# A change to a kernel

A Trainium2 kernel in raw Bass. Each change is traced through the code before it is run; then its result is given, and at the end why.

## The inputs

The reference program's inputs, by name, type and shape:

~~~text
L0_attn_x: float32 [1, 4096, 256]
L0_attn_Wq: float32 [256, 256]
L0_attn_bq: float32 [256]
L0_attn_Wk: float32 [256, 256]
L0_attn_bk: float32 [256]
L0_attn_Wv: float32 [256, 256]
L0_attn_bv: float32 [256]
L0_attn_Wo: float32 [256, 256]
L0_attn_bo: float32 [256]
L0_ffn_w1_w: float32 [1024, 256]
L0_ffn_w1_s: float32 [1024]
L0_ffn_w2_w: float32 [1024, 256]
L0_ffn_w2_s: float32 [1024]
L0_ffn_h1_w: float32 [1024, 1024]
L0_ffn_h1_s: float32 [1024]
L0_ffn_h2_w: float32 [1024, 1024]
L0_ffn_h2_s: float32 [1024]
L0_ffn_w3_w: float32 [256, 1024]
L0_ffn_w3_s: float32 [256]
~~~

## The kernel

This version passes the check below. Parts that the changes do not touch are left out, as marked.

~~~python
import concourse.bass as bass
from concourse import mybir
from contextlib import ExitStack
import numpy as np
F32 = mybir.dt.float32
F32R = mybir.dt.float32r
BF16 = mybir.dt.bfloat16
ACT = mybir.ActivationFunctionType
ALU = mybir.AluOpType
AX = mybir.AxisListType
P = 128
T = 4096
D = 256
DH = D // P
HEADS = 16
HD = D // HEADS
CH = 512
NCH = T // CH
TPC = CH // P
NT = T // P
QUAD = 4
NQUAD = HEADS // QUAD
F = 1024
FK = F // P
VW = HD + 1
VROW = HEADS * VW + (32 - VW)
PARTS = 3
TERMS = [(0, 0), (0, 1), (1, 0), (1, 1), (0, 2), (2, 0)]
SROWS = HD * len(TERMS)
TURN = -1
TURN_LAG = 4
SLACK = 28 * CH
FIRST_EARLY = 3
FIRST_AHEAD = 4
RING_R = 4
RING_K = 3
RING_P = 4
MASKED = -1e30
EPS = 1e-5
def project(nc, block, keep, io, qp_d, kp_d, v_d, front):
    PAIRS = 2
    NU = PAIRS * NCH
    BUFS = 3
    SLOTS = 3
    with ExitStack() as ctx:
        def sb(name, shape, dt=F32):
            return ctx.enter_context(nc.sbuf_tensor("pr_" + name, shape, dt))
        def sem(name):
            return keep.enter_context(nc.semaphore("pr_" + name))
        w = [sb(f"w{a}", [P, DH, D]) for a in "qkv"]
        bias = sb("bias", [P, 2 * PAIRS])
        bv = sb("bv", [P, D])
        xt = sb("xt", [P, BUFS, DH, CH])
        cos = sb("cos", [P, BUFS, CH])
        sin = sb("sin", [P, BUFS, CH])
        lin = sb("lin", [P, 2, 2, CH])
        t1 = sb("t1", [P, 2, 2, CH])
        t2 = sb("t2", [P, 2, CH])
        full = sb("full", [P, 2, 2, CH])
        rest = sb("rest", [P, 2, 2, CH])
        parts = sb("parts", [P, SLOTS, PARTS, 2, CH], BF16)
        vals = sb("vals", [P, 2, 2, HEADS, VW])
        main_ps = [ctx.enter_context(nc.psum_tensor(f"pr_main{i}", [P, CH], F32)) for i in range(4)]
        v_ps = [ctx.enter_context(nc.psum_tensor(f"pr_v{i}", [P, 2, D], F32)) for i in range(2)]
        w_loaded = [sem(f"w{a}_loaded") for a in "qkv"]
        bias_loaded = sem("bias_loaded")
        bv_loaded = sem("bv_loaded")
        bias_ready = sem("bias_ready")
        x_loaded = [sem(f"x_loaded{u}") for u in range(BUFS)]
        cos_loaded = [sem(f"cos_loaded{u}") for u in range(BUFS)]
        sin_loaded = [sem(f"sin_loaded{u}") for u in range(BUFS)]
        v_ones = sem("v_ones")
        main_ready = sem("main_ready")
        lin_ready = sem("lin_ready")
        t1_ready = sem("t1_ready")
        t2_ready = sem("t2_ready")
        full_ready = sem("full_ready")
        hi_ready = sem("hi_ready")
        rest_ready = sem("rest_ready")
        mid_ready = sem("mid_ready")
        parts_ready = sem("parts_ready")
        parts_stored = [sem(f"parts_stored{s}") for s in range(SLOTS)]
        v_ready = sem("v_ready")
        v_taken = sem("v_taken")
        v_stored = [sem(f"v_stored{s}") for s in range(2)]
        def load_weight(queue, i, name):
            queue.dma_start(w[i][:, :, :], io[name].rearrange("(c p) o -> p c o", p=P)).then_inc(w_loaded[i], 16)
        def load(queue, n):
            u = n % BUFS
            queue.dma_start(xt[:, u, :, :], io["xT"][n]).then_inc(x_loaded[u], 16)
            queue.dma_start(cos[:, u, :], io["cos"][n]).then_inc(cos_loaded[u], 16)
            queue.dma_start(sin[:, u, :], io["sin"][n]).then_inc(sin_loaded[u], 16)
        @block.tensor
        def _(pe):
            def main(g):
                n, m = divmod(g, PAIRS)
                if m == 0:
                    pe.wait_ge(x_loaded[n % BUFS], 16 * (n // BUFS + 1))
                if n == 0:
                    pe.wait_ge(w_loaded[m], 16)
                for half in range(2):
                    if g >= 2:
                        pe.wait_ge(lin_ready, 2 * (g - 2) + half + 1)
                    bank = main_ps[2 * (g % 2) + half]
                    for c in range(DH):
                        last = nc.tensor.matmul(bank[:, :], w[m][:, c, half * P:(half + 1) * P], xt[:, n % BUFS, c, :],
                                                start=(c == 0), stop=(c == DH - 1))
                    last.then_inc(main_ready, 1)
            def values(n, i):
                if n == 0 and i == 0:
                    pe.wait_ge(w_loaded[2], 16)
                if n > 0:
                    pe.wait_ge(v_taken, 2 * (n - 1) + i + 1)
                for j in range(2):
                    tile = slice((2 * i + j) * P, (2 * i + j + 1) * P)
                    for c in range(DH):
                        last = nc.tensor.matmul(v_ps[i][:, j, :], xt[:, n % BUFS, c, tile], w[2][:, c, :],
                                                start=(c == 0), stop=(c == DH - 1))
                last.then_inc(v_ready, 1)
            for g in range(NU):
                main(g)
                values(*divmod(g, PAIRS))
        @block.scalar
        def _(act):
            def linear(g):
                m = g % PAIRS
                for half in range(2):
                    act.wait_ge(main_ready, 2 * g + half + 1)
                    if g >= 2:
                        act.wait_ge(t1_ready, 2 * (g - 2) + half + 1)
                        act.wait_ge(t2_ready, g - 1)
                    nc.scalar.activation(lin[:, g % 2, half, :], main_ps[2 * (g % 2) + half][:, :], ACT.Identity,
                                         bias=bias[:, 2 * m + half:2 * m + half + 1],
                                         scale=HD ** -0.5 if m == 0 else 1.0).then_inc(lin_ready, 1)
            load_weight(act, 0, "WqT")
            act.dma_start(bias[:, :], io["bias"]).then_inc(bias_loaded, 16)
            act.dma_start(cos[:, 0, :], io["cos"][0]).then_inc(cos_loaded[0], 16)
            act.dma_start(sin[:, 0, :], io["sin"][0]).then_inc(sin_loaded[0], 16)
            for n in range(1, BUFS):
                load(act, n)
            act.wait_ge(bias_ready, 1)
            linear(0)
            for g in range(NU + 1):
                if g + 1 < NU:
                    linear(g + 1)
                if g < NU:
                    act.wait_ge(full_ready, 2 * g + 2)
                    if g >= SLOTS:
                        act.wait_ge(parts_stored[g % SLOTS], 16 * 2 * (g // SLOTS))
                    nc.scalar.activation(parts[:, g % SLOTS, 0, :, :], full[:, g % 2, :, :], ACT.Copy).then_inc(hi_ready, 1)
                if g >= 1:
                    act.wait_ge(rest_ready, g)
                    nc.scalar.activation(parts[:, (g - 1) % SLOTS, 1, :, :], rest[:, (g - 1) % 2, :, :], ACT.Copy
                                         ).then_inc(mid_ready, 1)
                n, m = divmod(g, PAIRS)
                if m == 1 and 1 <= n and n - 1 + BUFS < NCH:
                    act.wait_ge(v_ready, 2 * n)
                    act.wait_ge(t1_ready, 2 * PAIRS * n)
                    act.wait_ge(t2_ready, PAIRS * n)
                    load(act, n - 1 + BUFS)
        @block.gpsimd
        def _(pool):
            nc.gpsimd.memset(vals[:, :, :, :, :], 1.0).then_inc(v_ones, 1)
            nc.gpsimd.memset(front.vq[:, NT * QUAD * VW:], 0.0).then_inc(front.pad_ready, 1)
            for g in range(NU):
                n, m = divmod(g, PAIRS)
                if m == 0:
                    pool.wait_ge(cos_loaded[n % BUFS], 16 * (n // BUFS + 1))
                for half in range(2):
                    pool.wait_ge(lin_ready, 2 * g + half + 1)
                    if g >= 2:
                        pool.wait_ge(full_ready, 2 * (g - 2) + half + 1)
                    nc.gpsimd.tensor_tensor(t1[:, g % 2, half, :], lin[:, g % 2, half, :], cos[:, n % BUFS, :], ALU.mult
                                            ).then_inc(t1_ready, 1)
        @block.vector
        def _(dve):
            dve.wait_ge(bias_loaded, 16)
            nc.vector.tensor_scalar(bias[:, 0:2], bias[:, 0:2], HD ** -0.5, None, ALU.mult).then_inc(bias_ready, 1)
            for g in range(NU + 2):
                n, m = divmod(g, PAIRS)
                if g < NU:
                    if m == 0:
                        dve.wait_ge(sin_loaded[n % BUFS], 16 * (n // BUFS + 1))
                    dve.wait_ge(lin_ready, 2 * g + 2)
                    if g >= 1:
                        dve.wait_ge(full_ready, 2 * g)
                    nc.vector.tensor_tensor(t2[:, :, :], lin[:, g % 2, :, :],
                                            sin[:, n % BUFS, :].unsqueeze(1).broadcast_to([P, 2, CH]), ALU.mult
                                            ).then_inc(t2_ready, 1)
                if 1 <= g <= NU:
                    dve.wait_ge(hi_ready, g)
                    if g >= 3:
                        dve.wait_ge(parts_ready, g - 2)
                    nc.vector.tensor_tensor(rest[:, (g - 1) % 2, :, :], full[:, (g - 1) % 2, :, :], parts[:, (g - 1) % SLOTS, 0, :, :],
                                            ALU.subtract).then_inc(rest_ready, 1)
                if g < NU:
                    dve.wait_ge(t2_ready, g + 1)
                    for half, op in enumerate((ALU.subtract, ALU.add)):
                        dve.wait_ge(t1_ready, 2 * g + half + 1)
                        nc.vector.tensor_tensor(full[:, g % 2, half, :], t1[:, g % 2, half, :], t2[:, 1 - half, :], op
                                                ).then_inc(full_ready, 1)
                if 2 <= g:
                    dve.wait_ge(mid_ready, g - 1)
                    nc.vector.tensor_tensor(parts[:, (g - 2) % SLOTS, 2, :, :], rest[:, (g - 2) % 2, :, :],
                                            parts[:, (g - 2) % SLOTS, 1, :, :], ALU.subtract).then_inc(parts_ready, 1)
                if g < NU:
                    if g == 0:
                        dve.wait_ge(v_ones, 1)
                        dve.wait_ge(bv_loaded, 16)
                    dve.wait_ge(v_ready, g + 1)
                    if n > 0:
                        dve.wait_ge(v_stored[m], 32 * n)
                    for j in range(2):
                        last = nc.vector.tensor_tensor(
                            vals[:, m, j, :, 0:HD], v_ps[m][:, j, :].rearrange("p (h d) -> p h d", d=HD),
                            bv[:, :].rearrange("p (h d) -> p h d", d=HD), ALU.add)
                    last.then_inc(v_taken, 1)
        @block.sync
        def _(sp):
            sp.dma_start(xt[:, 0, :, :], io["xT"][0]).then_inc(x_loaded[0], 16)
            load_weight(sp, 2, "WvT")
            load_weight(sp, 1, "WkT")
            sp.dma_start(bv[:, :], io["bv"].partition_broadcast(P)).then_inc(bv_loaded, 16)
            for dst, src in ((front.ident32, "ident"), (front.mask32, "mask"), (front.causal, "causal")):
                sp.dma_start(dst[:, :], io[src]).then_inc(front.consts_loaded, 16)
            sp.dma_start(front.kst[SROWS:SROWS + PARTS, :, :].rearrange("p h t -> p (h t)").bitcast(F32), io["ones"]).then_inc(front.ones_loaded, 16)
            for g in range(NU):
                n, m = divmod(g, PAIRS)
                early = n - 2
                if 0 <= early < FIRST_EARLY:
                    if m == 0:
                        for slot in range(SLOTS):
                            sp.wait_ge(parts_stored[slot], 16 * 2 * len(range(slot, PAIRS * (early + 1), SLOTS)))
                    front.load_first(sp, qp_d, kp_d, early, range(m, len(TERMS), PAIRS))
                sp.wait_ge(parts_ready, g + 1)
                for half in range(2):
                    sp.dma_start((qp_d, kp_d)[m].rearrange("a (p f) n t -> f p a n t", f=2)[half, :, :, n, :],
                                 parts[:, g % SLOTS, :, half, :]).then_inc(parts_stored[g % SLOTS], 16)
                sp.wait_ge(v_taken, g + 1)
                for j in range(2):
                    sp.dma_start(v_d[:, :, n, 2 * m + j, :].rearrange("q p e -> p q e"),
                                 vals[:, m, j, :, :].rearrange("p (q h) e -> p q (h e)", q=NQUAD)
                                 ).then_inc(v_stored[m], 16)
            for s in range(SLOTS):
                sp.wait_ge(parts_stored[s], 16 * 2 * len(range(s, NU, SLOTS)))
            for i in range(2):
                sp.wait_ge(v_stored[i], 32 * NCH)
    return dict(lin_ready=(lin_ready, 2 * NU), v_taken=(v_taken, 2 * NCH),
                v_stored0=(v_stored[0], 32 * NCH), v_stored1=(v_stored[1], 32 * NCH))
def attend_plan():
    blocks = []
    for quad in range(NQUAD):
        blocks += [(quad, c) for c in (range(NCH) if quad % 2 == 0 else reversed(range(NCH)))]
    units = [(n, i, h, s) for n, (_, c) in enumerate(blocks) for i in range(TPC) for h in range(QUAD) for s in range(c + 1)]
    groups = [(n, j) for n, (_, c) in enumerate(blocks) for j in range(TPC * (c + 1))]
    last_unit = {x[0]: k for k, x in enumerate(units)}
    turn_after = {min(k + TURN_LAG, len(units) - 1): n for n, k in last_unit.items()}
    rows = []
    for k, x in enumerate(units):
        rows.append(x)
        if k in turn_after:
            rows.append((turn_after[k], TURN, 0, 0))
    return blocks, rows, groups
def row_width(c, i, s):
    return CH if s < c else (i + 1) * P
def key_start(c, j):
    return max(0, j * P - c * CH)
def rows_before_keys(blocks, rows, groups):
    turn_at = {n: r for r, (n, i, _, _) in enumerate(rows) if i == TURN}
    size = [QUAD * TPC * (c * CH + (TPC + 1) * P // 2) for _, c in blocks]
    total = sum(size)
    before, r, row_cols, key_cols, start = [], 0, 0, 0, 0
    for n, j in groups:
        c = blocks[n][1]
        for h in range(QUAD):
            if (j, h) == (0, 0):
                start = key_cols
            rise = size[n + 1] if n + 1 < NQUAD * NCH else 0
            lead = size[n] + (key_cols - start) * (rise - size[n]) // size[n]
            if blocks[n][0] not in (0, NQUAD - 1):
                lead = max(size)
            goal = min(total, key_cols + lead + SLACK)
            while r < len(rows) and (row_cols < goal or rows[r][1] == TURN):
                m, i, _, s = rows[r]
                row_cols += 0 if i == TURN else row_width(blocks[m][1], i, s)
                r += 1
            assert r > turn_at[n]
            before.append(r)
            key_cols += CH - key_start(c, j)
    assert r == len(rows)
    return before
def attend(nc, block, keep, io, qp_d, kp_d, v_d, max_d, o_d, front, prep, projected):
    blocks, rows, groups = attend_plan()
    before = rows_before_keys(blocks, rows, groups)
    NB = len(blocks)
    NG = len(groups)
    last_row = {n: r for r, (n, i, _, _) in enumerate(rows) if i != TURN}
    turn_at = {n: r for r, (n, i, _, _) in enumerate(rows) if i == TURN}
    last_group = {n: g for g, (n, _) in enumerate(groups)}
    out_after = {min(g + 1, NG - 1): n for n, g in last_group.items()}
    diagonal_at = [r for r, (n, i, _, s) in enumerate(rows) if i != TURN and s == blocks[n][1]]
    diagonal = {r: k for k, r in enumerate(diagonal_at)}
    MR = PARTS * QUAD * TPC
    PREP_QUAD = NQUAD - 1
    prep_block = blocks.index((PREP_QUAD, NCH - 1))
    rows_done = min(g for g in range(NG) if before[QUAD * g + QUAD - 1] == len(rows))
    with ExitStack() as ctx:
        def sb(name, shape, dt=F32):
            return ctx.enter_context(nc.sbuf_tensor("at_" + name, shape, dt))
        def sem(name):
            return keep.enter_context(nc.semaphore("at_" + name))
        qst = [front.qst, sb("q_stack1", [P, NCH, QUAD, CH], BF16)]
        kst = [front.kst, sb("k_stack1", [P, QUAD, T], BF16)]
        vq = [front.vq, sb("values1", [P, NT * QUAD * VW + 32 - VW])]
        probs = sb("probs", [P, RING_P, QUAD, CH])
        outs = sb("outs", [P, 2, CH])
        ident32, mask32, masked = front.ident32, front.mask32, front.masked
        ident = sb("ident", [P, P], BF16)
        mask = sb("mask", [P, P], BF16)
        causal = front.causal
        segmax = sb("segmax", [P, 2, QUAD * TPC, NCH])
        negmax = sb("negmax", [P, QUAD * TPC])
        maxrest = sb("maxrest", [P, QUAD * TPC])
        maxparts = sb("maxparts", [P, 2, PARTS, QUAD * TPC], BF16)
        maxrows = sb("maxrows", [MR, 2, P], BF16)
        row_ps = [ctx.enter_context(nc.psum_tensor(f"at_row{i}", [P, CH], F32)) for i in range(RING_R)]
        key_ps = [ctx.enter_context(nc.psum_tensor(f"at_key{i}", [P, CH], F32)) for i in range(RING_K)]
        o_ps = ctx.enter_context(nc.psum_tensor("at_o", [P, CH], F32))
        consts_ready = sem("consts_ready")
        pad_ready = sem("pad_ready")
        ones_loaded = [front.ones_loaded, sem("ones_loaded1")]
        first_loaded = front.first_loaded
        stacks_loaded = [sem(f"stacks_loaded{q}") for q in range(NQUAD)]
        values_loaded = [sem(f"values_loaded{q}") for q in range(NQUAD)]
        rows_ready = sem("rows_ready")
        rows_taken = sem("rows_taken")
        split = sem("split")
        maxparts_ready = sem("maxparts_ready")
        max_spilled = sem("max_spilled")
        max_stored = [sem(f"max_stored{i}") for i in range(4)]
        keys_ready = sem("keys_ready")
        probs_ready = sem("probs_ready")
        probs_used = sem("probs_used")
        out_taken = sem("out_taken")
        out_stored = [sem(f"out_stored{i}") for i in range(2)]
        @block.gpsimd
        def _(pool):
            def load(u, quad):
                q_v = qp_d.rearrange("a (q h d) n t -> a q d h n t", q=NQUAD, d=HD)
                k_v = kp_d.rearrange("a (q h d) n t -> a q d h (n t)", q=NQUAD, d=HD)
                start = 6 if quad == 1 else last_group[(quad - 1) * NCH - 1] + 1
                for r, (qa, ka) in enumerate(TERMS):
                    part = slice(r * HD, (r + 1) * HD)
                    for h in range(QUAD):
                        pool.wait_ge(probs_used, start + 7 * (QUAD * r + h) // 2)
                        pool.dma_start(qst[u][part, :, h, :], q_v[qa, quad, :, h]).then_inc(stacks_loaded[quad], 16)
                        pool.dma_start(kst[u][part, h, :], k_v[ka, quad, :, h]).then_inc(stacks_loaded[quad], 16)
            def load_values(u, quad):
                pool.dma_start(vq[u][:, 0:NT * QUAD * VW], v_d[quad].rearrange("p n i e -> p (n i e)")
                               ).then_inc(values_loaded[quad], 16)
            for i in range(2):
                pool.wait_ge(*projected[f"v_stored{i}"])
            load_values(0, 0)
            nc.gpsimd.memset(vq[1][:, NT * QUAD * VW:], 0.0).then_inc(pad_ready, 1)
            for quad in range(1, NQUAD):
                load(quad % 2, quad)
                load_values(quad % 2, quad)
            pool.wait_ge(probs_used, last_group[PREP_QUAD * NCH - 1] + 1)
            prep.fill(pool)
            prep.inverse_root(pool, 0)
        @block.sync
        def _(sp):
            def store_max(n):
                u, c = blocks[n][0] % 2, blocks[n][1]
                sp.wait_ge(rows_taken, turn_at[n] + 1)
                sp.dma_start(max_d[n].rearrange("a (r x) -> (a r) x", x=P), maxrows[:, n % 2, :]).then_inc(max_spilled, 16)
                sp.wait_ge(max_spilled, 16 * (n + 1))
                if n >= 4:
                    sp.wait_ge(max_stored[n % 4], 16 * (n // 4))
                sp.dma_start(qst[u][SROWS:SROWS + PARTS, c, :, :].rearrange("a h t -> a (h t)"), max_d[n]
                             ).then_inc(max_stored[n % 4], 16)
            def store_out(n):
                quad, c = blocks[n]
                sp.wait_ge(out_taken, n + 1)
                for h in range(QUAD):
                    sp.dma_start(o_d[c, :, quad * QUAD + h, :], outs[32 * h:32 * h + VW, n % 2, :]).then_inc(out_stored[n % 2], 16)
            sp.dma_start(kst[1][SROWS:SROWS + PARTS, :, :].rearrange("p h t -> p (h t)").bitcast(F32), io["ones"]).then_inc(ones_loaded[1], 16)
            for c in range(FIRST_EARLY, FIRST_AHEAD):
                front.load_first(sp, qp_d, kp_d, c)
            done = 0
            for g in range(NG):
                for h in range(QUAD):
                    for r in range(done, before[QUAD * g + h]):
                        n, i, _, _ = rows[r]
                        if i == TURN:
                            store_max(n)
                            if n + FIRST_AHEAD < NCH:
                                front.load_first(sp, qp_d, kp_d, n + FIRST_AHEAD)
                    done = before[QUAD * g + h]
                if g in out_after:
                    n = out_after[g]
                    store_out(n)
                    if n == prep_block:
                        prep.load_consts(sp)
                    if n == prep_block + 1:
                        sp.wait_ge(out_stored[prep_block % 2], 16 * QUAD * (prep_block // 2 + 1))
                        prep.load(sp, 0)
                if g == rows_done:
                    prep.spread(sp, 0)
            prep.store_x1(sp, 0)
        @block.tensor
        def _(pe):
            def row_unit(r):
                n, i, h, s = rows[r]
                if r >= RING_R:
                    pe.wait_ge(rows_taken, r - RING_R + 1)
                bank = row_ps[r % RING_R]
                if i == TURN:
                    if n == 0:
                        pe.wait_ge(consts_ready, 2)
                    pe.wait_ge(maxparts_ready, n + 1)
                    nc.tensor.matmul(bank[0:MR, 0:P], maxparts[:, n % 2, :, :].rearrange("p a r -> p (a r)"), ident[:, :],
                                     start=True, stop=True).then_inc(rows_ready, 1)
                    return
                quad, c = blocks[n]
                u = quad % 2
                w = row_width(c, i, s)
                last = nc.tensor.matmul(bank[:, 0:w], qst[u][0:SROWS, c, h, i * P:(i + 1) * P],
                                        kst[u][0:SROWS, h, s * CH:s * CH + w], start=True, stop=True)
                last.then_inc(rows_ready, 1)
            def key_unit(g, h):
                n, j = groups[g]
                quad, c = blocks[n]
                u = quad % 2
                m = QUAD * g + h
                q0 = key_start(c, j)
                if m >= RING_K:
                    pe.wait_ge(probs_ready, m - RING_K + 1)
                bank = key_ps[m % RING_K]
                last = nc.tensor.matmul(bank[:, q0:CH], kst[u][0:SROWS + PARTS, h, j * P:(j + 1) * P],
                                        qst[u][0:SROWS + PARTS, c, h, q0:CH], start=True, stop=(j < TPC * c))
                if j >= TPC * c:
                    last = nc.tensor.matmul(bank[:, q0:q0 + P], ident[:, :], mask[:, :], start=False, stop=True)
                last.then_inc(keys_ready, 1)
            def values(g):
                n, j = groups[g]
                quad, c = blocks[n]
                u = quad % 2
                q0 = key_start(c, j)
                if j == 0 and n > 0:
                    pe.wait_ge(out_taken, n)
                if j == 0 and n % NCH == 0:
                    pe.wait_ge(values_loaded[quad], 16)
                    if quad == 1:
                        pe.wait_ge(pad_ready, 1)
                pe.wait_ge(probs_ready, QUAD * (g + 1))
                for h in range(QUAD):
                    at = j * QUAD * VW + h * VW
                    last = nc.tensor.matmul(o_ps[32 * h:32 * h + 32, q0:CH], vq[u][:, at:at + 32],
                                            probs[:, g % RING_P, h, q0:CH], start=(j == 0), stop=(g == last_group[n]))
                last.then_inc(probs_used, 1)
            pe.wait_ge(*projected["lin_ready"])
            pe.wait_ge(front.pad_ready, 1)
            done = 0
            for g, (n, j) in enumerate(groups):
                for h in range(QUAD):
                    for r in range(done, before[QUAD * g + h]):
                        m, i, head, s = rows[r]
                        if (i, head, s) == (0, 0, 0):
                            quad, c = blocks[m]
                            if quad == 0:
                                pe.wait_ge(first_loaded[c], 12 * 16)
                            elif m % NCH == 0:
                                pe.wait_ge(stacks_loaded[quad], 2 * QUAD * len(TERMS) * 16)
                        row_unit(r)
                    done = before[QUAD * g + h]
                    if (n, j, h) == (0, 0, 0):
                        pe.wait_ge(*projected["v_taken"])
                    if j == 0 and h == 0:
                        if n % NCH == 0 and n < 2 * NCH:
                            pe.wait_ge(ones_loaded[n // NCH], 16)
                        pe.wait_ge(max_stored[n % 4], 16 * (n // 4 + 1))
                    key_unit(g, h)
                if g > 0:
                    values(g - 1)
                i = g - rows_done - 4
                if i == 0:
                    pe.wait_ge(rows_taken, len(rows))
                if 0 <= i < TPC:
                    prep.project(pe, 0, i, row_ps[i // 2])
                if i == 12:
                    prep.turn(pe, 0, row_ps)
            values(NG - 1)
        @block.vector
        def _(dve):
            def segment(r):
                n, i, h, s = rows[r]
                w = row_width(blocks[n][1], i, s)
                dve.wait_ge(rows_ready, r + 1)
                if s == blocks[n][1]:
                    if diagonal[r] >= 2:
                        dve.wait_ge(rows_taken, diagonal_at[diagonal[r] - 2] + 1)
                    nc.vector.tensor_tensor_reduce(out=masked[:, diagonal[r] % 2, 0:w], in0=row_ps[r % RING_R][:, 0:w], in1=causal[:, CH - w:CH],
                                                   scale=1.0, scalar=MASKED, op0=ALU.add, op1=ALU.max,
                                                   accum_out=segmax[:, n % 2, h * TPC + i, s:s + 1]).then_inc(rows_taken, 1)
                    return
                nc.vector.tensor_reduce(segmax[:, n % 2, h * TPC + i, s:s + 1], row_ps[r % RING_R][:, 0:w],
                                        op=ALU.max, axis=AX.X).then_inc(rows_taken, 1)
            def finish(n):
                c = blocks[n][1]
                dve.wait_ge(rows_taken, last_row[n] + 1)
                nc.vector.tensor_reduce(negmax[:, :], segmax[:, n % 2, :, 0:c + 1], op=ALU.max, axis=AX.X, negate=True
                                        ).then_inc(split, 1)
                dve.wait_ge(split, 4 * n + 1)
                nc.vector.tensor_copy(maxparts[:, n % 2, 0, :], negmax[:, :]).then_inc(split, 1)
                dve.wait_ge(split, 4 * n + 2)
                nc.vector.tensor_tensor(maxrest[:, :], negmax[:, :], maxparts[:, n % 2, 0, :], ALU.subtract).then_inc(split, 1)
                dve.wait_ge(split, 4 * n + 3)
                nc.vector.tensor_copy(maxparts[:, n % 2, 1, :], maxrest[:, :]).then_inc(split, 1)
                dve.wait_ge(split, 4 * n + 4)
                nc.vector.tensor_tensor(maxparts[:, n % 2, 2, :], maxrest[:, :], maxparts[:, n % 2, 1, :], ALU.subtract
                                        ).then_inc(maxparts_ready, 1)
            def take_turn(r):
                n = rows[r][0]
                dve.wait_ge(rows_ready, r + 1)
                if n >= 2:
                    dve.wait_ge(max_spilled, 16 * (n - 1))
                nc.vector.tensor_copy(maxrows[:, n % 2, :], row_ps[r % RING_R][0:MR, 0:P]).then_inc(rows_taken, 1)
            dve.wait_ge(front.consts_loaded, 48)
            nc.vector.tensor_copy(ident[:, :], ident32[:, :]).then_inc(consts_ready, 1)
            nc.vector.tensor_copy(mask[:, :], mask32[:, :]).then_inc(consts_ready, 1)
            for r, (n, i, _, _) in enumerate(rows):
                if i == TURN:
                    take_turn(r)
                else:
                    segment(r)
                    if r == last_row[n]:
                        finish(n)
                        if n == NB - 2:
                            prep.invert_den(dve, 0)
            prep.scale(dve, 0)
            dve.wait_ge(prep.filled, 1)
            dve.wait_ge(prep.consts_loaded, prep.CONSTS)
            prep.norm(dve, 0, row_ps)
            for i, (high, low) in enumerate((front.w1, front.w2)):
                dve.wait_ge(prep.w_loaded[i], 16)
                split_weight(dve, high[:, :, :], low[:, :, :], front.w_raw[i][:, :, :], prep.w_split, 2 * i)
                if i == 0:
                    prep.split_x1t(dve, 0, row_ps)
        @block.scalar
        def _(act):
            def take_out(n):
                act.wait_ge(probs_used, last_group[n] + 1)
                if n >= 2:
                    act.wait_ge(out_stored[n % 2], 16 * QUAD * (n // 2))
                nc.scalar.activation(outs[:, n % 2, :], o_ps[:, :], ACT.Copy).then_inc(out_taken, 1)
            for g, (n, j) in enumerate(groups):
                q0 = key_start(blocks[n][1], j)
                if g >= RING_P:
                    act.wait_ge(probs_used, g - RING_P + 1)
                for h in range(QUAD):
                    m = QUAD * g + h
                    act.wait_ge(keys_ready, m + 1)
                    nc.scalar.activation(probs[:, g % RING_P, h, q0:CH], key_ps[m % RING_K][:, q0:CH], ACT.Exp
                                         ).then_inc(probs_ready, 1)
                if g in out_after:
                    take_out(out_after[g])
    return dict(probs_used=(probs_used, NG), probs_ready=(probs_ready, QUAD * NG), out_taken=(out_taken, NB),
                out_stored0=(out_stored[0], 16 * QUAD * (NB // 2)), out_stored1=(out_stored[1], 16 * QUAD * (NB // 2)))
class Front:
    def __init__(self, nc, ctx):
        W = DH * F
        STACK = NCH * QUAD * CH // 2
        VALUES = (NT * QUAD * VW + 32 - VW + 7) // 8 * 8
        X1T = 2 * DH * CH
        SMALL = 2 * P + 4 * FK + D + 64
        base = -(-nc.sbuf_base // 32) * 32
        ctx.enter_context(nc.sbuf_tensor("fr_words", [P, 2 * STACK + VALUES + 2 * X1T + SMALL], F32))
        def place(name, at, shape, dt=F32):
            return nc.alloc_sbuf_tensor_at("fr_" + name, shape, dt, offset=base + 4 * at)
        def sem(name):
            return ctx.enter_context(nc.semaphore("fr_" + name))
        self.qst = place("q_stack", 0, [P, NCH, QUAD, CH], BF16)
        self.kst = place("k_stack", STACK, [P, QUAD, T], BF16)
        self.vq = place("values", 2 * STACK, [P, NT * QUAD * VW + 32 - VW])
        self.w1 = [place(f"w1_{a}", k * W, [P, DH, F], F32R) for k, a in enumerate("hl")]
        self.w2 = [place(f"w2_{a}", (2 + k) * W, [P, DH, F], F32R) for k, a in enumerate("hl")]
# ... lines 588 to 615 left out
        self.consts_loaded = sem("consts_loaded")
        self.pad_ready = sem("pad_ready")
        self.ones_loaded = sem("ones_loaded")
        self.first_loaded = [sem(f"first_loaded{c}") for c in range(NCH)]
# ... lines 620 to 624 left out
    def h2_part(self, b, c):
        return self.h2[:, 4 * b:4 * b + 4, c * P:(c + 1) * P]
    def split_h2(self, nc, dve, m, c, source):
# ... lines 628 to 630 left out
        nc.vector.tensor_tensor(self.h2_part(1, c), src, self.h2_part(0, c).bitcast(F32), ALU.subtract).then_inc(self.h2_ready, 1)
    def load_first(self, queue, qp_d, kp_d, c, terms=range(len(TERMS))):
        q_v = qp_d.rearrange("a (q h d) n t -> a q d n h t", q=NQUAD, d=HD)
        k_v = kp_d.rearrange("a (q h d) n t -> a q d n h t", q=NQUAD, d=HD)
        for r in terms:
            qa, ka = TERMS[r]
            part = slice(r * HD, (r + 1) * HD)
            queue.dma_start(self.qst[part, c, :, :], q_v[qa, 0, :, c]).then_inc(self.first_loaded[c], 16)
            queue.dma_start(self.kst[part, :, c * CH:(c + 1) * CH], k_v[ka, 0, :, c]).then_inc(self.first_loaded[c], 16)
def split_weight(dve, high, low, raw, split, done):
    dve.tensor_copy(high, raw).then_inc(split, 1)
    dve.wait_ge(split, done + 1)
    dve.tensor_tensor(low, raw, high.bitcast(F32), ALU.subtract).then_inc(split, 1)
class Prepare:
    def __init__(self, nc, ctx, io, front, o_d, x1_d, den_d):
        def sem(name):
            return ctx.enter_context(nc.semaphore("pp_" + name))
        self.nc, self.io, self.front = nc, io, front
        self.o_d, self.x1_d, self.den_d = o_d, x1_d, den_d
        self.den = ctx.enter_context(nc.sbuf_tensor("pp_den", [P, 2, HEADS * CH // P], F32))
# ... lines 651 to 671 left out
    def fill(self, pool):
        front = self.front
        self.nc.gpsimd.memset(front.power[:, :], -0.5).then_inc(self.filled, 1)
        pool.wait_ge(self.filled, 1)
    def load_consts(self, queue):
# ... lines 677 to 683 left out
    CONSTS = 16 * 5
    COPIES = P // HEADS
    def load(self, queue, n):
        u, c = n % 2, NCH - 1 - n
        queue.dma_start(self.den[:, u, :], self.o_d[c, HD].rearrange("h (a b) -> (h a) b", b=HEADS * CH // P)
                        ).then_inc(self.den_loaded[u], 16)
        queue.dma_start(self.front.o[:, u, :, :], self.o_d[c, 0:HD].rearrange("(a e) h t -> (e h) a t", a=DH)
                        ).then_inc(self.o_loaded[u], 16)
        queue.dma_start(self.front.x[:, u, :, :], self.io["x"].rearrange("(n i p) d -> n p i d", i=TPC, p=P)[c]
                        ).then_inc(self.x_loaded[u], 16)
# ... lines 694 to 702 left out
    def store_x1(self, queue, n):
        queue.wait_ge(self.x1_ready, TPC * (n + 1))
        queue.dma_start(self.x1_d[n], self.front.x1[:, :, :]).then_inc(self.x1_stored, 16)
    def inverse_root(self, pool, n):
        pool.wait_ge(self.var_ready, n + 1)
        self.nc.gpsimd.tensor_tensor(self.front.rstd[:, :], self.front.var[:, :], self.front.power[:, :], ALU.pow
                                     ).then_inc(self.rstd_ready, 1)
    def project(self, pe, n, i, bank):
# ... lines 711 to 724 left out
    def invert_den(self, dve, n):
        dve.wait_ge(self.den_loaded[n % 2], 16 * (n // 2 + 1))
        self.nc.vector.reciprocal(self.den[:, n % 2, :], self.den[:, n % 2, :]).then_inc(self.den_ready, 1)
# ... lines 728 to 734 left out
    NORM = 4
# ... lines 736 to 772 left out
def widen(nc, block, keep, io, h2_d, front, prep, attended):
    with ExitStack() as ctx:
        def sb(name, shape, dt=F32):
            return ctx.enter_context(nc.sbuf_tensor("wi_" + name, shape, dt))
        def sem(name):
            return keep.enter_context(nc.semaphore("wi_" + name))
# ... lines 779 to 787 left out
        fb = [ctx.enter_context(nc.psum_tensor(f"wi_f{i}", [P, CH], F32)) for i in range(4)]
        pb = [ctx.enter_context(nc.psum_tensor(f"wi_p{i}", [P, CH], F32)) for i in range(2)]
# ... lines 790 to 798 left out
        h2_stored = [sem(f"h2_stored{s}") for s in range(2)]
        @block.gpsimd
        def _(pool):
            for n in range(1, NCH):
                prep.inverse_root(pool, n)
        @block.sync
        def _(sp):
            sp.wait_ge(*attended["probs_used"])
            for i in range(2):
                sp.wait_ge(*attended[f"out_stored{i}"])
            for k in range(FK):
                sp.dma_start(h1w_raw[:, :, k * P:(k + 1) * P],
                             io["h1T"].rearrange("(c p) f -> p c f", p=P)[:, :, k * P:(k + 1) * P]).then_inc(h1w_loaded[k], 16)
                if k == 1:
                    prep.load(sp, 1)
            for n in range(NCH):
                if n + 1 < NCH:
                    prep.spread(sp, n + 1)
                if n + 2 < NCH:
                    prep.load(sp, n + 2)
                if n == NCH - 1:
                    sp.wait_ge(prep.turned, DH * NCH)
                    sp.wait_ge(prep.x1_stored, 16 * NCH)
                    for c in range(FK):
                        sp.dma_start(front.h2w_raw[:, c, :], io["h2T"][c * P:(c + 1) * P, :]).then_inc(front.h2w_loaded, 16)
                    for s in range(2):
                        sp.wait_ge(h2_stored[s], 16 * FK // 2)
                    for b in range(2):
                        sp.dma_start(front.h2f[b][:, :, :], h2_d[0][:, b * FK // 2:(b + 1) * FK // 2, :]).then_inc(front.h2_loaded, 16)
                for k in range(FK):
                    if k == FK - 1 and n + 1 < NCH:
                        prep.store_x1(sp, n + 1)
                    sp.wait_ge(hid_taken, n * FK + k + 1)
                    sp.dma_start(h2_d[n, :, k, :], h2[:, k % 2, :]).then_inc(h2_stored[k % 2], 16)
            for s in range(2):
                sp.wait_ge(h2_stored[s], 16 * NCH * FK // 2)
            sp.wait_ge(prep.x1_stored, 16 * NCH)
        @block.tensor
        def _(pe):
            def product(bank, w, moving, count, cols, made=None, before=0):
                m = 0
                for c in range(count):
                    if made is not None:
                        pe.wait_ge(made, before + c + 1)
                    for a, b in ((0, 0), (0, 1), (1, 0)):
                        last = nc.tensor.matmul(bank[:, :], w[a][:, c, cols], moving(b, c),
                                                start=(m == 0), stop=(m == 3 * count - 1))
                        m += 1
                return last
            pe.wait_ge(prep.w_split, 4)
            for name in ("probs_ready", "out_taken"):
                pe.wait_ge(*attended[name])
            for n in range(NCH):
                x1t = front.x1t[n % 2]
                pe.wait_ge(prep.x1t_ready, DH * (n + 1))
                for k in range(FK):
                    cols = slice(k * P, (k + 1) * P)
                    if k >= 2:
                        pe.wait_ge(pair_taken, n * FK + k - 1)
                    elif n > 0:
                        pe.wait_ge(hid_taken, (n - 1) * FK + 6 + 2 * k)
                    product(fb[2 * (k % 2)], front.w1, lambda b, c: x1t[:, b, c, :], DH, cols)
                    product(fb[2 * (k % 2) + 1], front.w2, lambda b, c: x1t[:, b, c, :], DH, cols).then_inc(pair_ready, 1)
                for k in range(FK):
                    if n + 1 < NCH and k == 4:
                        pe.wait_ge(prep.x1t_ready, DH * (n + 1))
                        for i in range(TPC):
                            prep.project(pe, n + 1, i, pb[i // 2])
                    if n + 1 < NCH and k == 7:
                        prep.turn(pe, n + 1, pb)
                    if n == 0:
                        pe.wait_ge(h1w_split, 2 * (k + 1))
                    if k < 4:
                        pe.wait_ge(pair_taken, n * FK + 7 + k // 2)
                    else:
                        pe.wait_ge(hid_taken, n * FK + k - 3)
                    product(fb[k % 4], h1w, lambda b, c: h1[b][:, c, :], FK, slice(k * P, (k + 1) * P),
                            h1_ready if k == 0 else None, FK * n).then_inc(hid_ready, 1)
        @block.scalar
        def _(act):
            act.wait_ge(prep.consts_loaded, prep.CONSTS)
            for n in range(NCH):
                for k in range(FK):
                    act.wait_ge(pair_ready, n * FK + (k + 1))
                    nc.scalar.activation(silu[:, k % 2, :], fb[2 * (k % 2)][:, :], ACT.Silu, scale=front.s1[:, k:k + 1]
                                         ).then_inc(silu_ready, 1)
                for k in range(FK):
                    act.wait_ge(hid_ready, n * FK + (k + 1))
                    if n * FK + k >= 2:
                        act.wait_ge(h2_stored[k % 2], 16 * (n * FK // 2 + k // 2))
                    nc.scalar.activation(h2[:, k % 2, :], fb[k % 4][:, :], ACT.Gelu, scale=front.hs[:, k:k + 1]
                                         ).then_inc(hid_taken, 1)
        @block.vector
        def _(dve):
            def split_h1w(k):
                cols = slice(k * P, (k + 1) * P)
                dve.wait_ge(h1w_loaded[k], 16)
                split_weight(dve, h1w[0][:, :, cols], h1w[1][:, :, cols], h1w_raw[:, :, cols], h1w_split, 2 * k)
            for n in range(NCH):
                for k in range(FK):
                    if n + 1 < NCH and k == 4:
                        prep.invert_den(dve, n + 1)
                    dve.wait_ge(silu_ready, n * FK + (k + 1))
                    nc.vector.scalar_tensor_tensor(out=gated[:, k % 2, :], in0=fb[2 * (k % 2) + 1][:, :],
                                                   scalar=front.s2[:, k:k + 1], in1=silu[:, k % 2, :],
                                                   op0=ALU.mult, op1=ALU.mult).then_inc(pair_taken, 1)
                    dve.wait_ge(pair_taken, n * FK + (k + 1))
                    nc.vector.tensor_copy(h1[0][:, k, :], gated[:, k % 2, :]).then_inc(h1_high, 1)
                    dve.wait_ge(h1_high, n * FK + (k + 1))
                    nc.vector.tensor_tensor(h1[1][:, k, :], gated[:, k % 2, :], h1[0][:, k, :].bitcast(F32), ALU.subtract
                                            ).then_inc(h1_ready, 1)
                    if n == 0 and k in (3, 5):
                        split_h1w((k - 3) // 2)
                if n == 0:
                    for k in range(2, FK):
                        split_h1w(k)
                if n + 1 < NCH:
                    prep.scale(dve, n + 1)
                    prep.norm(dve, n + 1, pb)
                    prep.split_x1t(dve, n + 1, pb)
                else:
                    dve.wait_ge(pair_ready, NCH * FK)
                    dve.wait_ge(front.h2w_loaded, FK * 16)
                    for c in range(FK):
                        split_weight(dve, front.h2w_high[:, c, :], front.h2w_low[:, c, :], front.h2w_raw[:, c, :],
                                     front.h2w_split, 2 * c)
                    dve.wait_ge(front.h2_loaded, 32)
                    for c in range(FK):
                        dve.wait_ge(hid_ready, n * FK + c + 1)
                        front.split_h2(nc, dve, 0, c, front.h2f)
    return dict(hid_ready=(hid_ready, NCH * FK), hid_taken=(hid_taken, NCH * FK))
def narrow(nc, block, keep, io, x1_d, h2_d, out, front, widened):
    with ExitStack() as ctx:
        def sb(name, shape, dt=F32):
            return ctx.enter_context(nc.sbuf_tensor("na_" + name, shape, dt))
        def sem(name):
            return keep.enter_context(nc.semaphore("na_" + name))
# ... lines 936 to 952 left out
        hb = [ctx.enter_context(nc.psum_tensor(f"na_h{i}", [P, CH], F32)) for i in range(4)]
        yb = [ctx.enter_context(nc.psum_tensor(f"na_y{i}", [P, CH], F32)) for i in range(2)]
# ... lines 955 to 973 left out
        NORM = 3
# ... lines 975 to 980 left out
        def h2_count(m, u):
            return (m + (2 - u)) * 16
        @block.gpsimd
        def _(pool):
            nc.gpsimd.memset(power[:, :], -0.5).then_inc(power_ready, 1)
            pool.wait_ge(power_ready, 1)
            with pool.Fori(0, NCH - 1) as n:
                pool.wait_ge(var_ready, n + 1)
                nc.gpsimd.tensor_tensor(rstd[:, :], var[:, :], power[:, :], ALU.pow).then_inc(rstd_ready, 1)
            for p in range(2):
                pair = slice(2 * p, 2 * p + 2)
                pool.wait_ge(var_ready, NCH + p)
                nc.gpsimd.tensor_tensor(rstd[:, pair], var[:, pair], power[:, pair], ALU.pow).then_inc(rstd_ready, 1)
        @block.sync
        def _(sp):
            sp.dma_start(hs[:, :], io["hs2"]).then_inc(consts_loaded, 16)
            sp.dma_start(s3[:, :], io["s3"].partition_broadcast(P)).then_inc(consts_loaded, 16)
            def load_h2(n, u):
                for b in range(2):
                    sp.dma_start(h2f[u][b][:, :, :], h2_d[n][:, b * FK // 2:(b + 1) * FK // 2, :]).then_inc(h2_loaded[u], 16)
            sp.wait_ge(front.h2_loaded, 32)
            sp.sem_inc(h2_loaded[0], 32)
            load_h2(1, 1)
            sp.dma_start(x1[:, :, :], x1_d[0]).then_inc(x1_loaded, 16)
            sp.sem_inc(out_stored, 16)
            for n in range(NCH):
                if n + 2 < NCH:
                    sp.wait_ge(h2_ready, n * FK + FK)
                    load_h2(n + 2, n % 2)
                if n + 1 < NCH:
                    sp.wait_ge(y_scaled, n + 1)
                    sp.dma_start(x1[:, :, :], x1_d[n + 1]).then_inc(x1_loaded, 16)
                rows = out.rearrange("(n i p) d -> n p i d", i=TPC, p=P)[NCH - 1 - n]
                if n + 1 < NCH:
                    sp.wait_ge(out_ready, n * TPC + TPC)
                    sp.dma_start(rows, y[:, :, :]).then_inc(out_stored, 16)
                else:
                    for p in range(2):
                        pair = slice(2 * p, 2 * p + 2)
                        sp.wait_ge(out_ready, n * TPC + 2 * p + 2)
                        sp.dma_start(rows[:, pair, :], y[:, pair, :]).then_inc(out_stored, 16)
            sp.wait_ge(out_stored, 16 * (NCH + 2))
        @block.tensor
        def _(pe):
            pe.wait_ge(*widened["hid_taken"])
            pe.wait_ge(front.h2w_split, 2 * FK)
            pe.sem_inc(y_ready, 2)
            pe.sem_inc(hid_ready, FK)
            def body(n, u, prepare, fetch):
                for k in range(FK):
                    pe.wait_ge(hid_taken, n * FK + (k + 1))
                    cols = slice(k * P, (k + 1) * P)
                    m = 0
                    for c in range(FK):
                        if k == 0:
                            pe.wait_ge(h2_ready, n * FK + (c + 1))
                        for a, b in ((0, 0), (0, 1), (1, 0)):
                            last = nc.tensor.matmul(hb[k % 4][:, :], h2w[a][:, c, cols], front.h2_part(b, c),
                                                    start=(m == 0), stop=(m == 3 * FK - 1))
                            m += 1
                    last.then_inc(hid_ready, 1)
                pe.wait_ge(weight_split, 2)
                for i in range(TPC):
                    tile = slice(i * P, (i + 1) * P)
                    m = 0
                    for c in range(FK):
                        if i == 0:
                            pe.wait_ge(h3_ready, n * FK + (c + 1 + 2))
                        for a, b in ((0, 0), (0, 1), (1, 0)):
                            last = nc.tensor.matmul(yb[i // 2][:, (i % 2) * D:(i % 2 + 1) * D], h3[b][:, c, tile],
                                                    w3[a][:, c, :], start=(m == 0), stop=(m == 3 * FK - 1))
                            m += 1
                    if i % 2:
                        last.then_inc(y_ready, 1)
            chunks(pe, body)
        @block.scalar
        def _(act):
            act.dma_start(w3_raw[:, :, :], io["w3T"].rearrange("(c p) o -> p c o", p=P)).then_inc(w3_loaded, 16)
            act.sem_inc(hid_taken, 4)
            act.wait_ge(consts_loaded, 32)
            def body(n, u, prepare, fetch):
                for k in range(FK):
                    act.wait_ge(hid_ready, n * FK + (k + 1 + FK))
                    act.wait_ge(h3_ready, n * FK + (k + 1))
                    nc.scalar.activation(h3f[:, k % 2, :], hb[k % 4][:, :], ACT.Gelu, scale=hs[:, k:k + 1]
                                         ).then_inc(hid_taken, 1)
            chunks(act, body)
# ... lines 1068 to 1142 left out
_SHAPES = {
# ... lines 1144 to 1150 left out
def build(nc, io, out):
    qp_d = nc.dram_tensor("q_parts", [PARTS, D, NCH, CH], BF16, kind="Internal").ap()
    kp_d = nc.dram_tensor("k_parts", [PARTS, D, NCH, CH], BF16, kind="Internal").ap()
    v_d = nc.dram_tensor("values", [NQUAD, P, NCH, TPC, QUAD * VW], F32, kind="Internal").ap()
    max_d = nc.dram_tensor("maxima", [NQUAD * NCH, PARTS, QUAD * CH], BF16, kind="Internal").ap()
    o_d = nc.dram_tensor("outputs", [NCH, VW, HEADS, CH], F32, kind="Internal").ap()
    x1_d = nc.dram_tensor("x1", [NCH, P, TPC, D], F32, kind="Internal").ap()
    h2_d = nc.dram_tensor("hidden2", [NCH, P, FK, CH], F32, kind="Internal").ap()
    den_d = nc.dram_tensor("denominators", [NCH, HEADS, CH], F32, kind="Internal").ap()
    with ExitStack() as ctx:
        front = Front(nc, ctx)
        prep = Prepare(nc, ctx, io, front, o_d, x1_d, den_d)
        block = ctx.enter_context(nc.Block())
        projected = project(nc, block, ctx, io, qp_d, kp_d, v_d, front)
        attended = attend(nc, block, ctx, io, qp_d, kp_d, v_d, max_d, o_d, front, prep, projected)
        widened = widen(nc, block, ctx, io, h2_d, front, prep, attended)
        narrow(nc, block, ctx, io, x1_d, h2_d, out, front, widened)
def shape_constants():
    theta = np.float32(2500.0) ** (np.float32(-2.0) * np.arange(HD // 2, dtype=np.float32) / np.float32(HD))
    angle = np.arange(1, T + 1, dtype=np.float32)[None, :] * np.tile(theta, P // (HD // 2))[:, None]
# ... lines 1171 to 1181 left out
def kernel(**inputs):
# ... lines 1183 to 1186 left out
    def columns(v):
        return v.reshape(-1, P).T
    def halves(v):
        return v.reshape(HEADS, 2, HD // 2, -1).transpose(1, 0, 2, 3).reshape(D, -1)
# ... lines 1191 to 1203 left out
    io = {k: nc.dram_tensor("in_" + k, s, F32, kind="ExternalInput").ap() for k, s in _SHAPES.items()}
    out = nc.dram_tensor("out", [T, D], F32, kind="ExternalOutput").ap()
# ... lines 1206 to 1209 left out
~~~

## The check

Each version is built for the chip and then run in the instruction-level simulator with its race detector on. The run must end, and the outputs must be finite and agree with the reference within bounds. A version can fail by a data race, a semaphore race, a deadlock, NaN or inf, wrong values, a read of memory that it has not written, or a refusal by the build. The simulator fills memory that was never written with NaN and refuses most reads of bytes that still belong to an earlier tile.

## Change 1, to the kernel above

~~~diff
--- before.py
+++ after.py
@@ -217,6 +217,11 @@
                     last.then_inc(v_taken, 1)
         @block.sync
         def _(sp):
+            def store_parts(g):
+                sp.wait_ge(parts_ready, g + 1)
+                for half in range(2):
+                    sp.dma_start((qp_d, kp_d)[g % PAIRS].rearrange("a (p f) n t -> f p a n t", f=2)[half, :, :, g // PAIRS, :],
+                                 parts[:, g % SLOTS, :, half, :]).then_inc(parts_stored[g % SLOTS], 16)
             sp.dma_start(xt[:, 0, :, :], io["xT"][0]).then_inc(x_loaded[0], 16)
             load_weight(sp, 2, "WvT")
             load_weight(sp, 1, "WkT")
@@ -224,23 +229,22 @@
             for dst, src in ((front.ident32, "ident"), (front.mask32, "mask"), (front.causal, "causal")):
                 sp.dma_start(dst[:, :], io[src]).then_inc(front.consts_loaded, 16)
             sp.dma_start(front.kst[SROWS:SROWS + PARTS, :, :].rearrange("p h t -> p (h t)").bitcast(F32), io["ones"]).then_inc(front.ones_loaded, 16)
-            for g in range(NU):
+            for g in range(NU + 2):
                 n, m = divmod(g, PAIRS)
-                early = n - 2
+                if g >= 2:
+                    store_parts(g - 2)
+                if g < NU:
+                    sp.wait_ge(v_taken, g + 1)
+                    for j in range(2):
+                        sp.dma_start(v_d[:, :, n, 2 * m + j, :].rearrange("q p e -> p q e"),
+                                     vals[:, m, j, :, :].rearrange("p (q h) e -> p q (h e)", q=NQUAD)
+                                     ).then_inc(v_stored[m], 16)
+                early = n - 3
                 if 0 <= early < FIRST_EARLY:
                     if m == 0:
                         for slot in range(SLOTS):
                             sp.wait_ge(parts_stored[slot], 16 * 2 * len(range(slot, PAIRS * (early + 1), SLOTS)))
                     front.load_first(sp, qp_d, kp_d, early, range(m, len(TERMS), PAIRS))
-                sp.wait_ge(parts_ready, g + 1)
-                for half in range(2):
-                    sp.dma_start((qp_d, kp_d)[m].rearrange("a (p f) n t -> f p a n t", f=2)[half, :, :, n, :],
-                                 parts[:, g % SLOTS, :, half, :]).then_inc(parts_stored[g % SLOTS], 16)
-                sp.wait_ge(v_taken, g + 1)
-                for j in range(2):
-                    sp.dma_start(v_d[:, :, n, 2 * m + j, :].rearrange("q p e -> p q e"),
-                                 vals[:, m, j, :, :].rearrange("p (q h) e -> p q (h e)", q=NQUAD)
-                                 ).then_inc(v_stored[m], 16)
             for s in range(SLOTS):
                 sp.wait_ge(parts_stored[s], 16 * 2 * len(range(s, NU, SLOTS)))
             for i in range(2):
~~~

### Trace

1. Hunk by hunk.
   - Hunk 1 adds `store_parts(g)` on sync. It waits `parts_ready >= g+1`, reads `parts` slot g % 3, writes `qp_d`/`kp_d` and adds 32 to `parts_stored[g % 3]`.
   - Hunk 2a makes the loop 18 trips instead of 16, with `store_parts(g - 2)` first.
   - Hunk 2b puts the `vals` stores (`v_taken`, `v_stored[m]`) next, for g < 16.
   - Hunk 2c changes `early = n - 2` to `n - 3` and places `load_first` after the stores.
   - Hunk 2d removes the in-trip `parts_ready, g + 1` wait that stood in front of the `v_taken` wait.

2. Coverage of the shifted store. At g = 0 and 1 no parts are stored. At g = 2, unit 0 is stored (slot 0, chunk 0, `qp_d`). At g = 9, unit 7 is stored (slot 1, m = 1, n = 3, `kp_d`). At g = 16 and 17, units 14 and 15 are stored. Vector runs `range(NU + 2)` and its trip 17 gives the sixteenth `parts_ready`, so the last wait is met. Totals per slot are 6, 5 and 5 units, which match the closing waits 192, 160 and 160. Each unit is stored once.

3. Can the new order hang? Scalar's hi copy of unit g waits for unit g-3 stored. That store is issued in sync trip g-1, which needs `v_taken >= g-1` (vector trip g-2) and `parts_ready >= g-2` (vector trip g-1). Vector trip g-1 needs hi of unit g-2 only. For g = 3, unit 0 is stored in sync trip 2, after `parts_ready >= 1` from vector trip 2 and `v_taken >= 2` from trip 1. Vector's own `v_stored[m] >= 32*n` at trip g needs the values store of unit g-2, issued in sync trip g-2 behind parts of unit g-4. Nothing points forward, so there is no cycle.

4. Does `load_first` still read finished DRAM? early = 0, 1, 2 falls at g = 6, 8, 10. At g = 6 the waits are 32, 32, 0, covering units 0 and 1, with units 0 to 4 issued. At g = 8 they are 64, 32, 32 (units 0 to 3). At g = 10 they are 64, 64, 64 (units 0 to 5).
   A later unit of a slot is in flight too: unit 3 shares slot 0 with unit 0. Could its increments meet the wait of 32? Unit 3 is issued only after its `parts_ready`, hence after its hi copy, and scalar waited `parts_stored[0] >= 32` before that copy. Unit 0 was complete, so the count is not mixed. The same holds for 6 against 3.
   Terms m, m+2, m+4 for m = 0, 1 give 12 DMAs per chunk, matching `12 * 16`. `attend` loads chunk 3 itself. This closes.

5. Now the removed order. Formerly, in trip 15, sync waited `parts_ready >= 16`, issued the parts of unit 15, waited `v_taken >= 16` and issued the last `vals` store. `v_stored[1] = 256` therefore meant that every vector write of `parts` had finished and that all parts DMAs were queued ahead. Now the last `vals` store goes out in trip 15 after only `parts_ready >= 14` and `v_taken >= 16`. Parts of units 14 and 15 come in trips 16 and 17. Who relies on `v_stored`?

6. Consumers in `attend`.
   - gpsimd: `pool.wait_ge(*projected[f"v_stored{i}"])` for both, then `load_values(0, 0)`, then `nc.gpsimd.memset(vq[1][:, NT * QUAD * VW:], 0.0)`.
   - sync writes `kst[1]` only after its closing waits on `parts_stored` and `v_stored`.
   - scalar writes `probs` only after `keys_ready`, which tensor gives after `max_stored[0]`; sync issues that behind those closing waits.
   - vector's own start is unchanged: the in-flight parts and values units at its last project trip are the same as before, except that parts 13 and 14 may be issued later, which is looked at in step 9.
   
   The gpsimd memset is the exposed access. `vq[1]` is allocated in `attend` after `project` released its stack, so the bytes need placing.

7. Bytes per partition from the common base.
   - `project`: three weights 6144; bias 16 (32 if padded) to 6176; bv to 7200; xt 12288 to 19488; cos to 25632; sin to 31776; lin to 39968; t1 to 48160; t2 to 52256; full to 60448; rest to 68640; parts 18432 to 87072; vals 4352 to 91424.
   - `attend`: q_stack1 8*4*512*2 = 32768; k_stack1 32768 to 65536; values1 starts at 65536. Its tail starts at 65536 + 2176*4 = 74240 and ends at 74300.
   
   A `parts` slot is 3*2*512*2 = 6144 bytes, so slot 0 is 68640 to 74784 and its part 2 is 72736 to 74784. The tail lies in part 2, half 1, of slot 0. A bias padding of 16 bytes more or less does not move it out.

8. Who uses that slot last? 15 % 3 = 0, so unit 15. Vector writes `parts[:, 0, 2, :, :]` in its trip 17, and sync's `store_parts(15)` reads it in trip 17. The memset needs `v_stored[0] = v_stored[1] = 256`, reachable after vector's trip 15. Is another chain present? gpsimd's last project work waits `lin_ready >= 32` and `full_ready >= 28`; none of these includes `parts_ready >= 16` or `parts_stored[0]`. `load_values(0, 0)` adds no wait. So the gpsimd memset and vector's write of the same bytes are unordered, and so are the memset and the DMA read.
   In the former order the write was covered by `parts_ready >= 16`. The read was covered because the values DMAs followed on the same queue: the Trainium skill on DMA states that when a later descriptor completes, an earlier one on that engine's queue has finished reading. Both covers are gone.

9. Remaining places. Vector's `ident` and `mask` come after probs (32768) and outs (4096) in `attend`, from about 111168 on, beyond the end of `vals` at 91424. They do not meet parts 13 and 14. `front.vq` and `v_d` are loaded after all values stores completed. Tensor's PSUM starts remain gated by `lin_ready` and `v_taken`, neither of which moved. The new operands are the old ones with the same shapes.

10. Weighing. Counts, DRAM reads and deadlock close. The `v_stored` wait no longer covers the last `parts` writes and reads, while gpsimd zeroes bytes inside slot 0. The conflict is an unordered pair on every schedule and occurs before the attention products could show wrong values. The forecast is a data race between the `vq[1]` tail memset and unit 15's `parts` accesses.

Verdict before the run: it fails with a data race (chance of passing: 5 in 100).

### Result

The version read memory that it had not written, or went out of bounds.

~~~text
RuntimeError: Attempt to read data for sbuf tensor pr_parts (id: 55) accessed memory that's potentially conflicting with
  - at_values1 (line 313, 
~~~

## Trying a fix

Step 8 found it. The message, cut after line 313, names a read of `pr_parts`: unit 15's store from slot 0. `at_values1` holds the tail that gpsimd zeroes. The memset must wait for `parts_stored[0] >= 192`; waiting there keeps the shifted store order.

~~~diff
--- before.py
+++ after.py
@@ -251,5 +251,6 @@
                 sp.wait_ge(v_stored[i], 32 * NCH)
     return dict(lin_ready=(lin_ready, 2 * NU), v_taken=(v_taken, 2 * NCH),
-                v_stored0=(v_stored[0], 32 * NCH), v_stored1=(v_stored[1], 32 * NCH))
+                v_stored0=(v_stored[0], 32 * NCH), v_stored1=(v_stored[1], 32 * NCH),
+                parts_stored0=(parts_stored[0], 16 * 2 * len(range(0, NU, SLOTS))))
 def attend_plan():
     blocks = []
@@ -366,4 +367,5 @@
                 pool.wait_ge(*projected[f"v_stored{i}"])
             load_values(0, 0)
+            pool.wait_ge(*projected["parts_stored0"])
             nc.gpsimd.memset(vq[1][:, NT * QUAD * VW:], 0.0).then_inc(pad_ready, 1)
             for quad in range(1, NQUAD):
~~~

Slot 0 gets six units of two DMAs, so 192 is its final total, and no later increment can mix in. It follows unit 15's reads, which follow vector's last write by `parts_ready >= 16`. Nothing in `project` needs gpsimd past that point, so no cycle arises. Other attend writers over the released bytes start behind sync's closing waits. The remaining risk is an overlap in left-out lines, which weighs little. Chance of passing: 93 in 100.

The patched version passed the check.

The run confirms that the added wait removes the refused read; the patched version was not run on a chip. The printed part of the message names only the two tensors; that the read is unit 15's store follows from the byte counts and the waits. The patch cures the fault and gives up the tail memset's overlap with the last slot 0 stores. "The memset must wait for" names one cure: `ones_loaded[1]`, filled behind sync's closing waits, would also serve. "Other attend writers over the released bytes" holds for SBUF only: row products start in PSUM behind `lin_ready`.

## Why change 1 failed

The check's text speaks of bytes that still belong to an earlier tile; the message shows that a late read of an old tensor, `pr_parts`, is refused too where a new one, `at_values1`, may hold the bytes. Before the change, `vals` stores followed each trip's `parts` stores on sync, so their semaphores also vouched that the parts had been written and read in SBUF. For the reads this holds ring by ring: a later packet's write, the semaphore's included, comes after an earlier packet's read, and both stores, 128 partitions each, run on the same 16 rings.

A chip could be harmed too: nothing stops the zeros from replacing 30 bf16 low-part elements per partition before they reach `kp_d` (not run; the numerical error may be small).

The trace in hindsight. Steps 5 to 8 reached the cause, and their byte counts hold on recount. Step 10 chose the wrong class: "The conflict is an unordered pair on every schedule" was taken to mean that the race report comes first. It did not test the check's own rule on bytes belonging to another tile, although step 7 had found two tensor names over the same bytes. That pointed to a refused read.

The same step ranked the pair of the memset and "unit 15's `parts` accesses" without separating vector's write from the DMA's read; the message speaks of a read. The conclusions of steps 2, 3 and 4 hold.

To carry over. When stores are moved later on a queue, find every wait that used a neighbouring store's semaphore as proof that they were done, and lay the next phase's tensors over the freed bytes. If the reuse is under a new tensor name and a late read remains, weigh the refused read against the race report.
